# Layer-norm statistics and scale broadcast moved one round earlier in the four-engine schedule, with the gate, blend and SO steps reordered around them

A Trainium2 kernel in raw Bass, reviewed for correctness before it was run.

## The reference

~~~python
import numpy as np
import jax
import jax.numpy as jnp
def _softmax(x, axis=-1):
    return jax.nn.softmax(x, axis=axis)
def _gelu(x):
    return jax.nn.gelu(x, approximate=True)
def _silu(x):
    return jax.nn.silu(x)
def _sigmoid(x):
    return jax.nn.sigmoid(x)
def _layernorm(x, axis=-1, eps=1e-05):
    m = jnp.mean(x, axis=axis, keepdims=True)
    v = jnp.var(x, axis=axis, keepdims=True)
    return (x - m) / jnp.sqrt(v + eps)
def _scatter_add(tgt, idx, src, axis=0):
    return tgt.at[idx].add(src)
def _segment_sum(src, seg, n):
    return jax.ops.segment_sum(src, seg, n)
kernel_name = 'mk_cond_resid_d4_seqx_r2_c9856a'
def setup_inputs(seed: int=0):
    np.random.seed(seed)
    _w = jnp.asarray
    def _rec_inputs():
        import jax
        import jax.numpy as jnp
        _rk = jax.random.key(seed)
        x = -0.000125 + 0.9999 * jax.random.normal(jax.random.fold_in(_rk, 1), (4, 1024, 512), jnp.float32)
        _lenS = 1024 - jax.random.randint(jax.random.fold_in(_rk, 7), (4,), 0, max(1, 1024 // 4) + 1, jnp.int32)
        _lenS2 = 1024 - jax.random.randint(jax.random.fold_in(_rk, 8), (4,), 0, max(1, 1024 // 4) + 1, jnp.int32)
        itok_B_0_15 = jax.random.randint(jax.random.fold_in(_rk, 11), (4,), 0, 16, jnp.int32)
        itok_B_0_7 = jax.random.randint(jax.random.fold_in(_rk, 12), (4,), 0, 8, jnp.int32)
        condB_tauraws = -5.74692 + 0.777674 * jax.random.normal(jax.random.fold_in(_rk, 13), (4,), jnp.float32)
        cond_256 = -0.000235209 + 0.019331 * jax.random.normal(jax.random.fold_in(_rk, 14), (4, 128), jnp.float32)
        condB_bn2 = jnp.zeros((4,), jnp.float32)
        cond_1024 = -4.10585e-05 + 0.0199478 * jax.random.normal(jax.random.fold_in(_rk, 16), (4, 512), jnp.float32)
        return (x, itok_B_0_15, itok_B_0_7, condB_tauraws, cond_256, condB_bn2, cond_1024)
    x, itok_B_0_15, itok_B_0_7, condB_tauraws, cond_256, condB_bn2, cond_1024 = _rec_inputs()
    def _L0_cond_setup():
        import jax, jax.numpy as jnp
        import numpy as np
        B, N, DIM = (32, 512, 512)
        HID = 2048
        PART = 128
        OUT = 512
        SHARED = OUT - PART
        E = 16
        key = jax.random.key(seed)
        ks = jax.random.split(key, 8)
        s = 0.02
        return {'x': jax.random.normal(ks[0], (B, N, DIM), dtype=jnp.float32), 'indices': jax.random.randint(ks[1], (B,), 0, E, dtype=jnp.int64), 'fc1_w': jax.random.normal(ks[2], (HID, DIM), dtype=jnp.float32) * s, 'fc1_b': jnp.zeros((HID,), dtype=jnp.float32), 'fc2_w': jax.random.normal(ks[3], (SHARED, HID), dtype=jnp.float32) * s, 'fc2_b': jnp.zeros((SHARED,), dtype=jnp.float32), 'experts_w': jax.random.normal(ks[4], (E, PART, HID), dtype=jnp.float32) * s, 'experts_b': jnp.zeros((E, PART), dtype=jnp.float32)}
    _L0_cond_all = _L0_cond_setup()
    _L0_cond_in = {k: v for k, v in _L0_cond_all.items() if k in ('fc1_w', 'fc1_b', 'fc2_w', 'fc2_b', 'experts_w', 'experts_b')}
    del _L0_cond_all
    def _L1_cond_setup():
        import jax, jax.numpy as jnp
        import numpy as np
        S, O, H = (8, 512, 512)
        B, N = (32, 256)
        key = jax.random.key(seed)
        k1, k2, k3, k4 = jax.random.split(key, 4)
        x = jax.random.normal(k1, (B, N, H), dtype=jnp.float32)
        subject_id = jax.random.randint(k2, (B,), 0, S)
        wbound = jnp.sqrt(2.0 / 6.0) * jnp.sqrt(3.0 / H)
        weight = jax.random.uniform(k3, (S, O, H), minval=-wbound, maxval=wbound, dtype=jnp.float32)
        bbound = 1.0 / jnp.sqrt(H)
        bias = jax.random.uniform(k4, (S, O), minval=-bbound, maxval=bbound, dtype=jnp.float32)
        return {'x': x, 'subject_id': subject_id, 'weight': weight, 'bias': bias}
    _L1_cond_all = _L1_cond_setup()
    _L1_cond_in = {k: v for k, v in _L1_cond_all.items() if k in ('weight', 'bias')}
    del _L1_cond_all
    def _L2_cond_setup():
        import jax, jax.numpy as jnp
        import numpy as np
        import math
        B, T, E, D = (4, 1024, 512, 4)
        def _tau_init(t):
            a = 0.1 ** (1.0 / max(t - 1, 1))
            tt = -math.log(max(a, 1e-10))
            return math.log(math.exp(tt) - 1 + 1e-10)
        def causal_ema(b, tau_raw):
            alpha = jnp.exp(-jax.nn.softplus(tau_raw)).astype(b.dtype)
            def step(h, bt):
                h = alpha * h + bt
                return (h, h)
            h0 = jnp.zeros((b.shape[0], b.shape[2]), b.dtype)
            _, hs = jax.lax.scan(step, h0, jnp.swapaxes(b, 0, 1))
            return jnp.swapaxes(hs, 0, 1)
        key = jax.random.key(seed)
        ks = jax.random.split(key, 10)
        s = 0.02
        return {'x': jax.random.normal(ks[0], (B, T, E), jnp.float32), 'tau_ctx': jnp.float32(_tau_init(max(T // 2, 4))), 'tau_raws': jnp.array([_tau_init(max(T // 2 ** i, 2)) for i in range(D)], jnp.float32), 'Wg': jax.random.normal(ks[1], (E, 2 * E), jnp.float32) * s, 'bg': jnp.full((E,), -0.5, jnp.float32), 'Wn1': jax.random.normal(ks[2], (E // 4, E), jnp.float32) * s, 'bn1': jnp.zeros((E // 4,), jnp.float32), 'Wn2': jax.random.normal(ks[3], (D, E // 4), jnp.float32) * s, 'bn2': jnp.zeros((D,), jnp.float32), 'blend': jax.random.normal(ks[4], (D, E), jnp.float32) * s, 'Wsoma': jax.random.normal(ks[5], (E, E), jnp.float32) * s, 'bsoma': jnp.zeros((E,), jnp.float32), 'Wtemp': jax.random.normal(ks[6], (E, E), jnp.float32) * s, 'btemp': jnp.zeros((E,), jnp.float32), 'Wout': jax.random.normal(ks[7], (E, E), jnp.float32) * s, 'gamma': jnp.ones((E,), jnp.float32), 'beta': jnp.zeros((E,), jnp.float32)}
    _L2_cond_all = _L2_cond_setup()
    _L2_cond_in = {k: v for k, v in _L2_cond_all.items() if k in ('tau_ctx', 'Wg', 'bg', 'Wn1', 'bn1', 'Wsoma', 'bsoma', 'Wtemp', 'btemp', 'Wout', 'gamma', 'beta')}
    del _L2_cond_all
    def _L3_cond_setup():
        import jax, jax.numpy as jnp
        import numpy as np
        INPUT_DIM = 512
        OUTPUT_DIM = 512
        NUM_CATEGORIES = 16
        B, S = (32, 256)
        key = jax.random.key(seed)
        kx, kw, kb, ki = jax.random.split(key, 4)
        k = 1.0 / np.sqrt(INPUT_DIM)
        x = jax.random.normal(kx, (B, S, INPUT_DIM), dtype=jnp.float32)
        weight = jax.random.uniform(kw, (NUM_CATEGORIES, INPUT_DIM, OUTPUT_DIM), dtype=jnp.float32, minval=-k, maxval=k)
        bias = jax.random.uniform(kb, (NUM_CATEGORIES, OUTPUT_DIM), dtype=jnp.float32, minval=-k, maxval=k)
        emb_ids = jax.random.randint(ki, (B,), 0, NUM_CATEGORIES, dtype=jnp.int64)
        return {'x': x, 'emb_ids': emb_ids, 'weight': weight, 'bias': bias}
    _L3_cond_all = _L3_cond_setup()
    _L3_cond_in = {k: v for k, v in _L3_cond_all.items() if k in ('weight', 'bias')}
    del _L3_cond_all
    return {'x': x, 'itok_B_0_15': itok_B_0_15, 'itok_B_0_7': itok_B_0_7, 'condB_tauraws': condB_tauraws, 'cond_256': cond_256, 'condB_bn2': condB_bn2, 'cond_1024': cond_1024, 'L0_cond_fc1_w': _L0_cond_in['fc1_w'], 'L0_cond_fc1_b': _L0_cond_in['fc1_b'], 'L0_cond_fc2_w': _L0_cond_in['fc2_w'], 'L0_cond_fc2_b': _L0_cond_in['fc2_b'], 'L0_cond_experts_w': _L0_cond_in['experts_w'], 'L0_cond_experts_b': _L0_cond_in['experts_b'], 'L1_cond_weight': _L1_cond_in['weight'], 'L1_cond_bias': _L1_cond_in['bias'], 'L2_cond_tau_ctx': _L2_cond_in['tau_ctx'], 'L2_cond_Wg': _L2_cond_in['Wg'], 'L2_cond_bg': _L2_cond_in['bg'], 'L2_cond_Wn1': _L2_cond_in['Wn1'], 'L2_cond_bn1': _L2_cond_in['bn1'], 'L2_cond_Wsoma': _L2_cond_in['Wsoma'], 'L2_cond_bsoma': _L2_cond_in['bsoma'], 'L2_cond_Wtemp': _L2_cond_in['Wtemp'], 'L2_cond_btemp': _L2_cond_in['btemp'], 'L2_cond_Wout': _L2_cond_in['Wout'], 'L2_cond_gamma': _L2_cond_in['gamma'], 'L2_cond_beta': _L2_cond_in['beta'], 'L3_cond_weight': _L3_cond_in['weight'], 'L3_cond_bias': _L3_cond_in['bias']}
def reference(x, itok_B_0_15, itok_B_0_7, condB_tauraws, cond_256, condB_bn2, cond_1024, L0_cond_fc1_w, L0_cond_fc1_b, L0_cond_fc2_w, L0_cond_fc2_b, L0_cond_experts_w, L0_cond_experts_b, L1_cond_weight, L1_cond_bias, L2_cond_tau_ctx, L2_cond_Wg, L2_cond_bg, L2_cond_Wn1, L2_cond_bn1, L2_cond_Wsoma, L2_cond_bsoma, L2_cond_Wtemp, L2_cond_btemp, L2_cond_Wout, L2_cond_gamma, L2_cond_beta, L3_cond_weight, L3_cond_bias):
    import jax
    import jax.numpy as jnp
    def _L0_cond_ref(x, indices, fc1_w, fc1_b, fc2_w, fc2_b, experts_w, experts_b):
        import jax, jax.numpy as jnp
        import numpy as np
        B, N, DIM = (32, 512, 512)
        HID = 2048
        PART = 128
        OUT = 512
        SHARED = OUT - PART
        E = 16
        h = jax.nn.gelu(jnp.einsum('bnd,hd->bnh', x, fc1_w) + fc1_b, approximate=False)
        shared = jnp.einsum('bnh,sh->bns', h, fc2_w) + fc2_b
        We = experts_w[indices]
        be = experts_b[indices]
        expert_x = jnp.einsum('bnh,bph->bnp', h, We) + be[:, None, :]
        return jnp.concatenate([shared, expert_x], axis=-1)
    def _L1_cond_ref(x, subject_id, weight, bias):
        import jax, jax.numpy as jnp
        import numpy as np
        S, O, H = (8, 512, 512)
        B, N = (32, 256)
        W = weight[subject_id]
        b = bias[subject_id]
        y = jnp.einsum('bnh,boh->bno', x, W) + b[:, None, :]
        return y
    def _L2_cond_ref(x, tau_ctx, tau_raws, Wg, bg, Wn1, bn1, Wn2, bn2, blend, Wsoma, bsoma, Wtemp, btemp, Wout, gamma, beta):
        import jax, jax.numpy as jnp
        import numpy as np
        import math
        B, T, E, D = (4, 1024, 512, 4)
        def _tau_init(t):
            a = 0.1 ** (1.0 / max(t - 1, 1))
            tt = -math.log(max(a, 1e-10))
            return math.log(math.exp(tt) - 1 + 1e-10)
        def causal_ema(b, tau_raw):
            alpha = jnp.exp(-jax.nn.softplus(tau_raw)).astype(b.dtype)
            def step(h, bt):
                h = alpha * h + bt
                return (h, h)
            h0 = jnp.zeros((b.shape[0], b.shape[2]), b.dtype)
            _, hs = jax.lax.scan(step, h0, jnp.swapaxes(b, 0, 1))
            return jnp.swapaxes(hs, 0, 1)
        ctx = causal_ema(x, tau_ctx)
        gate_in = jnp.concatenate([x, ctx], axis=-1)
        wg = jax.nn.sigmoid(jnp.einsum('btc,ec->bte', gate_in, Wg) + bg)
        gated = x * wg
        h1 = jax.nn.gelu(jnp.einsum('btc,hc->bth', x, Wn1) + bn1, approximate=False)
        mod = 0.5 + jax.nn.sigmoid(jnp.einsum('bth,dh->btd', h1, Wn2) + bn2)
        traces = jax.vmap(lambda tau, m: causal_ema(gated * m[..., None], tau))(tau_raws, jnp.moveaxis(mod, -1, 0))
        blend_w = jax.nn.softmax(blend, axis=0)
        temporal = jnp.einsum('dbtc,dc->btc', traces, blend_w)
        gate = jax.nn.sigmoid(jnp.einsum('btc,ec->bte', temporal, Wtemp) + btemp)
        soma = jax.nn.gelu(jnp.einsum('btc,ec->bte', x, Wsoma) + bsoma, approximate=False)
        out = jnp.einsum('btc,ec->bte', soma * gate, Wout)
        mu = out.mean(-1, keepdims=True)
        var = out.var(-1, keepdims=True)
        return (out - mu) / jnp.sqrt(var + 1e-05) * gamma + beta
    def _L3_cond_ref(x, emb_ids, weight, bias):
        import jax, jax.numpy as jnp
        import numpy as np
        INPUT_DIM = 512
        OUTPUT_DIM = 512
        NUM_CATEGORIES = 16
        B, S = (32, 256)
        ids = emb_ids.reshape(-1).astype(jnp.int32)
        w = weight[ids]
        b = bias[ids]
        return jnp.einsum('bsi,bij->bsj', x, w) + b[:, None, :]
    x = x + _L0_cond_ref(x, itok_B_0_15, L0_cond_fc1_w, L0_cond_fc1_b, L0_cond_fc2_w, L0_cond_fc2_b, L0_cond_experts_w, L0_cond_experts_b)
    x = x + _L1_cond_ref(x, itok_B_0_7, L1_cond_weight, L1_cond_bias)
    x = x + _L2_cond_ref(x, L2_cond_tau_ctx, condB_tauraws, L2_cond_Wg, L2_cond_bg, L2_cond_Wn1, L2_cond_bn1, cond_256, condB_bn2, cond_1024, L2_cond_Wsoma, L2_cond_bsoma, L2_cond_Wtemp, L2_cond_btemp, L2_cond_Wout, L2_cond_gamma, L2_cond_beta)
    x = x + _L3_cond_ref(x, itok_B_0_15, L3_cond_weight, L3_cond_bias)
    return x
_drawn_inputs = setup_inputs
def setup_inputs(seed=0):
    import zlib
    import numpy as np
    out = dict(_drawn_inputs(seed))
    spreads = {'condB_bn2': (0.0, 2.0),
     'L0_cond_fc1_b': (0.0, 0.1),
     'L0_cond_fc2_b': (0.0, 0.1),
     'L0_cond_experts_b': (0.0, 0.1),
     'L2_cond_bg': (-0.5, 0.6),
     'L2_cond_bn1': (0.0, 2.0),
     'L2_cond_bsoma': (0.0, 0.1),
     'L2_cond_btemp': (0.0, 0.794),
     'L2_cond_gamma': (1.0, 0.2),
     'L2_cond_beta': (0.0, 0.1)}
    factors = {'condB_tauraws': 8.0,
     'cond_256': 8.0,
     'cond_1024': 24.949,
     'L2_cond_Wn1': 8.0,
     'L3_cond_bias': 3.974}
    for name, (base, spread) in spreads.items():
        noise = np.random.default_rng([zlib.crc32(name.encode()), seed]).standard_normal(out[name].shape)
        drawn = base * np.exp(spread * noise) if base else spread * noise
        out[name] = jnp.asarray(drawn.astype(out[name].dtype))
    for name, factor in factors.items():
        out[name] = (out[name] * factor).astype(out[name].dtype)
    return out
~~~

## The kernel before

This version passed the check below.

Parts that the change does not touch are left out, as marked.

~~~python
import numpy as np
import concourse.bass as bass
from concourse import mybir
from contextlib import ExitStack
F32 = mybir.dt.float32
F32R = mybir.dt.float32r
I32 = mybir.dt.int32
ALU = mybir.AluOpType
ACT = mybir.ActivationFunctionType
AX = mybir.AxisListType
P = 128
B, SEQ, DIM = 4, 1024, 512
HID, EXPERTS, SUBJECTS = 2048, 16, 8
TAUS = 4
TOK = 512
HALVES = SEQ // TOK
NT = B * HALVES
KC = DIM // P
HC = HID // P
SH = KC - 1
KIB = 1024
SMALL = dict(fc1_b=HC, fc2_b=KC - 1, taus=1 + TAUS, blend=KC * TAUS, wn2=TAUS, bn1=1, bn2=1, bg=KC, bsoma=KC,
             btemp=KC, gamma=KC, beta=KC)
def build(nc, x, tok16, tok8, small, fc1_w, fc2_w, exp_w, exp_b, l1_w, l1_b, wg, wn1, wsoma, wtemp, wout,
          l3_w, l3_b, out):
    x2_dram = nc.dram_tensor("x2_dram", [NT, P, KC, TOK], F32, kind="Internal").ap()
    mod_dram = nc.dram_tensor("mod_dram", [NT, TAUS, TOK], F32, kind="Internal").ap()
    ctx = ExitStack()
    with ctx:
# ... lines 30 to 38 left out
        def sem(name):
            return ctx.enter_context(nc.semaphore(name))
        NB = KC + SH + 1
        CHUNK_KIB = 2 * NB * P * 4 // KIB
# ... lines 43 to 76 left out
        small_sb = const("small_sb", sum(SMALL.values()))
        at = dict(zip(SMALL, np.cumsum([0] + list(SMALL.values())).tolist()))
        (fc1_b_sb, fc2_b_sb, tau_sb, blend_sb, wn2_sb, bn1_sb, bn2_sb, bg_sb, bsoma_sb, btemp_sb, gamma_sb,
         beta_sb) = [small_sb[:, at[k]:at[k] + n] for k, n in SMALL.items()]
# ... lines 81 to 93 left out
        bank = [ctx.enter_context(nc.psum_tensor(f"bank{i}", [P, TOK], F32)) for i in range(8)]
        acc = bank[0:KC]
        RING_A = bank[KC:8]
# ... lines 97 to 114 left out
        s_x1lo = sem("s_x1lo")
        s_x2 = sem("s_x2")
        s_x2st = sem("s_x2st")
        s_xt = [sem(f"s_xt{s}") for s in range(3)]
        s_l3w = sem("s_l3w")
        s_w3hi = sem("s_w3hi")
        s_w3lo = sem("s_w3lo")
        s_cst = sem("s_cst")
        s_chain = sem("s_chain")
        s_exp = sem("s_exp")
        s_id = sem("s_id")
        s_pe = {k: sem("s_pe_" + k) for k in
                ("L1", "N1", "SO", "MO", "WG", "TE", "OU", "SS", "RB", "L3")}
        s_x2hi = sem("s_x2hi")
        s_x2lo = sem("s_x2lo")
        s_ctx = sem("s_ctx")
        s_ctxl = sem("s_ctxl")
        s_ctxhi = sem("s_ctxhi")
        s_ctxlo = sem("s_ctxlo")
        s_h1 = sem("s_h1")
        s_soma = sem("s_soma")
        s_mod = sem("s_mod")
        s_mst = sem("s_mst")
        s_mld = sem("s_mld")
        s_wgt = sem("s_wgt")
        s_gated = sem("s_gated")
        s_drive = sem("s_drive")
        s_trace = sem("s_trace")
        s_tracel = sem("s_tracel")
        s_blend0 = sem("s_blend0")
        s_blend = sem("s_blend")
        s_temphi = sem("s_temphi")
        s_templo = sem("s_templo")
        s_gate = sem("s_gate")
        s_spk = sem("s_spk")
        s_spkhi = sem("s_spkhi")
        s_spklo = sem("s_spklo")
        s_o = sem("s_o")
        s_sq = sem("s_sq")
        s_ssq = sem("s_ssq")
        s_std = sem("s_std")
        s_rstd = sem("s_rstd")
        s_diag = sem("s_diag")
        s_z = sem("s_z")
        s_x3 = sem("s_x3")
        s_x3hi = sem("s_x3hi")
        s_x3lo = sem("s_x3lo")
        s_y = sem("s_y")
        s_out = [sem(f"s_out{c}") for c in range(KC)]
        class Waits:
            def __init__(self, eng):
                self.eng, self.seen = eng, {}
            def __call__(self, s, value):
                if value > self.seen.get(s.name, 0):
                    self.seen[s.name] = value
                    self.eng.wait_ge(s, value)
        UNITS = NT * HC
        CONST_UNIT = HC + 10
        L1_UNIT = 5
        SPLIT_UNIT = HC - KC
        STAGES = []
        def stage_weights(parts, hi, lo, unit, free=None, center=False):
            STAGES.append((parts, hi, lo, unit, free, center))
            return len(STAGES)
        def blocks(n):
            return lambda st: st[:, :].rearrange("p (c n) -> p c n", n=P)[:, n[0]:n[1], :]
        def whole(st):
            return st[:, :]
        fc1_staged, fc2_staged, exp_staged, l1_staged = {}, {}, {}, {}
        for j in range(HC):
            unit = j - 2 if j >= 2 else -1
            fc1_staged[j] = stage_weights([(blocks((0, KC)), lambda e, s, j=j: fc1_w[j])],
                                          wa[:, j, 0, 0:KC, :], wa[:, j, 1, 0:KC, :], unit)
            fc2_staged[j] = stage_weights(
                [(blocks((0, SH)), lambda e, s, j=j: fc2_w[j]),
                 (blocks((SH, KC)), lambda e, s, j=j: exp_w[bass.ds(e[0], 1), :, j:j + 1, :]
                  .rearrange("e p a n -> p (e a) n"))],
                wa[:, j, 0, KC:NB, :], wa[:, j, 1, KC:NB, :], unit)
        for b in range(B):
            if b:
                for q in range(0, HC, KC):
                    t = HALVES * b - 1
                    n = stage_weights([(blocks((0, KC)), lambda e, s, b=b, q=q:
                                        exp_w[bass.ds(e[b], 1), :, q:q + KC, :].rearrange("e p a n -> p (e a) n"))],
                                      wa[:, q:q + KC, 0, NB - 1, :], wa[:, q:q + KC, 1, NB - 1, :],
                                      HC * t + q + KC + 3, (s_fc2, HC * t + q + KC))
                    for j in range(q, q + KC):
                        exp_staged[b, j] = n
            for c in range(KC):
                l1_staged[b] = stage_weights(
                    [(whole, lambda e, s, b=b, c=c: l1_w[bass.ds(s[b], 1), :, c:c + 1, :]
                      .rearrange("e p c n -> p (e c n)"))],
                    l1_hl[:, c, 0, :], l1_hl[:, c, 1, :],
                    HALVES * HC * b + L1_UNIT + KC + c if b else HC - 2 + c,
                    (s_pe["L1"], KC * HALVES * b) if b else None)
        b_staged = {}
        for name, dram, hl, kib, n_in in (("WG", wg, wg_hl, 32, 2 * KC), ("N1", wn1, wn1_hl, 64, 1),
                                          ("SO", wsoma, wsoma_hl, 96, KC), ("TE", wtemp, wtemp_hl, 184, KC),
                                          ("OU", wout, wout_hl, 112, KC)):
            for c in range(n_in):
                chunk = kib // CHUNK_KIB + c // 2
                src = lambda e, s, d=dram, c=c: d[:, c, :]
                if name == "N1":
                    hi, lo = [hl[:, a, :, :].rearrange("p c n -> p (c n)") for a in range(2)]
                    src = lambda e, s, d=dram: d.rearrange("p c n -> p (c n)")
                else:
                    hi, lo = hl[:, c, 0, :], hl[:, c, 1, :]
                unit, free = UNITS - HC + chunk + 3, (s_fc2, UNITS - HC + chunk + 1)
                if name == "TE":
                    free = (s_pe["L1"], KC * NT)
                if name in ("TE", "OU"):
                    unit = UNITS + 2 + (c if name == "TE" else KC + c) // 2
                b_staged[name, c] = stage_weights([(whole, src)], hi, lo, unit, free, center=name == "OU")
            b_staged[name] = b_staged[name, n_in - 1]
        staged_count, loaded = [0, 0], []
        for n, entry in enumerate(STAGES):
            staged_count[n % 2] += 16 * len(entry[0])
            loaded.append((s_st[n % 2], staged_count[n % 2]))
        centered = [n for n, entry in enumerate(STAGES) if entry[5]]
        split_behind = {}
        for n, entry in enumerate(STAGES):
            split_behind.setdefault(entry[3], []).append(n)
        assert [n for u in sorted(split_behind) for n in split_behind[u]] == list(range(len(STAGES)))
        assert max(u for u in split_behind if u < UNITS + 2) == UNITS
        CHUNKS = dict(L1=KC, N1=1, SO=KC, MO=1, WG=KC, TE=KC, OU=KC, SS=1, RB=1, L3=KC)
        LAG = dict(N1=0, MO=0, WG=0, SO=0, TE=1, OU=1, SS=2, RB=2, L3=2)
        READ = dict(L1=s_x2, N1=s_h1, SO=s_soma, MO=s_mod, WG=s_gated, TE=s_spk, SS=s_std, RB=s_z, L3=s_y)
        def chunk_read(k, i, m):
            if k == "fc1":
                return s_hlo, i + 1
            if k == "fc2":
                return s_x1, KC * i + m + 1
            if k == "OU":
                return (s_ssq, SH * i + m) if m else (s_sq, KC * i + 1)
            return READ[k], KC * (i + 1) if k == "RB" else CHUNKS[k] * i + m + 1
        def blended(q):
            n, d = divmod(q, TAUS)
            return (s_blend, (TAUS - 1) * n + d) if d else (s_blend0, n + 1)
        def chunks(k, ms=None):
            return [(k, LAG[k], m) for m in (range(CHUNKS[k]) if ms is None else ms)]
        def four(k, lag):
            return [(k, lag, m) for m in range(KC)]
        def rounds(steps, behind, first, last=None):
            had = set(first).union(*behind.values())
            order = list(first)
            for r in range(1, NT + 2):
                order += [(k, r - lag, m) for k, lag, m in (last if last and r == NT + 1 else steps)
                          if 0 <= r - lag < NT and (k, r - lag, m) not in had]
            return order
        LAST = NT - 1
        PE_A = {UNITS - 4: [("N1", 0, 0)], UNITS - 3: [("MO", 0, 0)]}
        for m in range(KC):
            PE_A[UNITS - 2 + m] = [("WG", 0, m)]
        PE_ORDER = rounds(
            chunks("N1") + [("WX", 0, 0)] + chunks("MO") + chunks("TE", [0]) + chunks("SS") + chunks("TE", [1]) +
            chunks("RB") + chunks("TE", [2, 3]) + [("WX", 0, 1), ("WX", 0, 2)] + chunks("WG") + chunks("OU") +
            chunks("L3") + chunks("SO"),
            PE_A, four("L1", LAST) + chunks("SO"))
        ACT_A = {UNITS - 5: [("X2H", 0, 0), ("X2H", 0, 1)],
                 UNITS - 4: [("X2H", 0, 2), ("X2H", 0, 3), ("CTXH", 0, 0), ("CTXH", 0, 1)],
                 UNITS - 3: [("N1", 0, 0), ("CTXH", 0, 2), ("CTXH", 0, 3)],
                 UNITS - 2: [("MO", 0, 0)],
                 UNITS - 1: [("WG", 0, 0), ("BL", 0, 0)],
                 UNITS: [("WG", 0, 1), ("BL", 0, 1), ("WG", 0, 2)] + four("X1H", LAST) + [("WG", 0, 3)]}
        ACT_ORDER = rounds(
            chunks("N1") + chunks("MO") + chunks("TE", [0]) + chunks("SS") + chunks("TE", [1, 2, 3]) +
            four("CTXH", 0) + four("SPKH", 1) + [("WG", 0, 0), ("BL", 0, 0)] + four("W3H", 2) +
            [("WG", 0, 1), ("WG", 0, 2), ("BL", 0, 1), ("WG", 0, 3)] + four("X3H", 2) +
            [("OU", 1, 0), ("BL", 0, 2), ("OU", 1, 1), ("OU", 1, 2), ("OU", 1, 3), ("BL", 0, 3),
             ("TEMPH", 0, 0), ("TEMPH", 0, 1), ("TEMPH", 0, 2), ("SO", 0, 0), ("TEMPH", 0, 3)] +
            chunks("SO", [1, 2, 3]) + four("X2H", -1),
            ACT_A,
            [("BL", 0, 2), ("ST TE", 0, 0), ("ST TE", 0, 1), ("SO", 0, 0), ("BL", 0, 3)] + chunks("SO", [1, 2, 3]) + [("ST TE", 0, 2), ("ST TE", 0, 3)] +
            four("X2H", 1) + four("TEMPH", 0) + [("N1", 1, 0)] + four("CTXH", 1) +
            [("MO", 1, 0), ("ST OU", 0, 0), ("ST OU", 0, 1)] + four("TE", 0) + [("ST OU", 0, 2), ("ST OU", 0, 3)])
        V_A = {UNITS - 5: [("X2L", 0, 0), ("X2L", 0, 1)],
               UNITS - 4: [("X2L", 0, 2), ("X2L", 0, 3), ("CTX", 0, 0)],
               UNITS - 3: [("CTX", 0, 1)],
               UNITS - 1: [("WG", 0, 0)],
               UNITS: [("WG", 0, 1)] + four("X1", LAST) + four("X1L", LAST)}
        V_ORDER = rounds(
            [("SS", 2, 0), ("SPK", 1, 0), ("SPK", 1, 1), ("Z", 2, 0), ("Z", 2, 1), ("X3", 2, 0), ("Z", 2, 2),
             ("X3", 2, 1), ("Z", 2, 3), ("X3", 2, 2), ("X3", 2, 3), ("SPK", 1, 2), ("SPK", 1, 3),
             ("CTX", 0, 0), ("CTX", 0, 1)] + four("SPKL", 1) + [("WG", 0, 0)] + four("W3L", 2) +
            [("WG", 0, 1)] + four("X3L", 2) + [("WG", 0, 2), ("OU", 1, 0), ("WG a", 0, 3), ("L3", 2, 0),
             ("L3", 2, 1), ("WG b", 0, 3), ("L3", 2, 2), ("WG c", 0, 3), ("L3", 2, 3)] +
            four("TEMPL", 0) + four("X2L", -1),
            V_A,
            [("WG", 0, 2)] + four("L1", LAST) + [("ST TE", 0, 0), ("ST TE", 0, 1), ("WG a", 0, 3),
             ("WG b", 0, 3), ("WG c", 0, 3), ("ST TE", 0, 2),
             ("ST TE", 0, 3)] + four("X2L", 1) + four("TEMPL", 0) + [("CTX", 1, 0), ("CTX", 1, 1),
             ("ST OU", 0, 0), ("ST OU", 0, 1)] + four("SPK", 0) + [("ST OU", 0, 2), ("ST OU", 0, 3)],
            [("SS", 2, 0), ("Z", 2, 0), ("Z", 2, 1), ("X3", 2, 0), ("Z", 2, 2), ("X3", 2, 1), ("X3L", 2, 0),
             ("Z", 2, 3), ("X3", 2, 2), ("X3L", 2, 1), ("X3", 2, 3), ("X3L", 2, 2), ("X3L", 2, 3)] +
            four("L3", 2))
        bank_of, before, holder = {}, {}, [None] * 8
        def take(key, n):
            bank_of[key], before[key], holder[n] = bank[n], holder[n], key
        ring = []
        for u in range(UNITS + 2):
            t, j = divmod(u, HC)
            if u < UNITS:
                ring.append(("fc1", u, 0))
            if 0 < t < NT and L1_UNIT <= j < L1_UNIT + KC:
                ring.append(("L1", t - 1, j - L1_UNIT))
            ring += PE_A.get(u, [])
        for n, key in enumerate(ring):
            take(key, KC + n % KC)
        for n in range(KC):
            holder[n] = ("fc2", NT - 1, n)
        in_turn = list(range(KC)) + [KC + (len(ring) + q) % KC for q in range(KC)]
        turn, begun = 0, set()
        for k, i, m in PE_ORDER:
            key = ("WG" if k == "WX" else k, i, m)
            if key in bank_of:
                begun.discard(key)
                continue
            while holder[in_turn[turn % 8]] in begun:
                turn += 1
            take(key, in_turn[turn % 8])
            turn += 1
            if k == "WX":
                begun.add(key)
        block = ctx.enter_context(nc.Block())
        @block.sync
        def _(eng):
            wait = Waits(eng)
            def load_part(n, part):
                columns_of, source = STAGES[n][0][part]
                eng.dma_start(columns_of(stage[n % 2]), source(expert, subject)).then_inc(s_st[n % 2], 16)
            def load_stage(n):
                wait(s_stlo, n - 1)
                for part in range(len(STAGES[n][0])):
                    load_part(n, part)
            expert = subject = None
            eng.dma_start(idx[0:1, 0:B], tok16).then_inc(s_idx, 16)
            eng.dma_start(idx[0:1, B:2 * B], tok8).then_inc(s_idx, 16)
            load_part(0, 0)
            for c in range(KC):
                eng.dma_start(x_raw[0][:, c, :], x[0, :, c, :]).then_inc(s_x0[c], 16)
            load_part(1, 0)
            wait(s_idx, 32)
            expert = [nc.sync.value_load(idx[0:1, b:b + 1], min_val=0, max_val=EXPERTS - 1) for b in range(B)]
            subject = [nc.sync.value_load(idx[0:1, B + b:B + b + 1], min_val=0, max_val=SUBJECTS - 1)
                       for b in range(B)]
            load_part(1, 1)
            def load_x(t):
                if t >= 2:
                    wait(s_x2st, 16 * (t - 1))
                eng.dma_start(x_raw[t % 2][:, :, :], x[t]).then_inc(s_xld[t % 2], 16)
            def store_x2(t):
                wait(s_x2, KC * (t + 1))
                eng.dma_start(x2_dram[t], x_raw[t % 2][:, :, :]).then_inc(s_x2st, 16)
            def load_xt_part(i, c):
                eng.dma_start(xt[i % 3][:, c, :], x2_dram[i, :, c, :]).then_inc(s_xt[i % 3], 16)
            def load_xt(i):
                if i == 0:
                    wait(s_x2st, 16 * (NT - 1))
                elif i == 1:
                    wait(s_pe["L1"], KC * NT)
                else:
                    wait(s_x2st, 16 * NT)
                for c in range(KC):
                    load_xt_part(i, c)
            def load_l3w(b):
                if b:
                    wait(s_pe["L3"], KC * HALVES * b)
                else:
                    wait(s_fc2, UNITS - HC + 2)
                eng.dma_start(l3w_raw[:, :, 1, :], l3_w[bass.ds(expert[b], 1), :, :, :]
                              .rearrange("e p c n -> p (e c) n")).then_inc(s_l3w, 16)
            transfers = [(STAGES[n - 2][3], lambda n=n: load_stage(n)) for n in range(2, len(STAGES))]
            transfers.append((3, lambda: load_x(1)))
            for t in range(NT - 1):
                done = HC * (t + 1) + L1_UNIT + KC
                transfers.append((done, lambda t=t: store_x2(t)))
                if t + 2 < NT:
                    transfers.append((done + 0.5, lambda t=t: load_x(t + 2)))
            transfers.append((UNITS - HC + L1_UNIT + KC + 0.5, lambda: load_xt(0)))
            transfers.append((UNITS - HC + L1_UNIT + KC + 0.6, lambda: load_l3w(0)))
            transfers.append((UNITS + 1, lambda: load_xt(1)))
            transfers.append((UNITS + 1.5, lambda: store_x2(NT - 1)))
            transfers.append((UNITS + 2.5, lambda: load_xt(2)))
            for _, transfer in sorted(transfers, key=lambda v: v[0]):
                transfer()
            for r in range(NT + 2):
                i = r - LAG["L3"]
                if i < 0:
                    continue
                if i % HALVES == HALVES - 1 and i + 1 < NT:
                    load_l3w((i + 1) // HALVES)
                for c in range(KC):
                    wait(s_y, KC * i + c + 1)
                    eng.dma_start(out[i, :, c, :], xt[i % 3][:, c, :]).then_inc(s_out[c], 16)
                    if c and i + 3 < NT:
                        wait(s_out[c - 1], 16 * (i + 1))
                        load_xt_part(i + 3, c - 1)
                if i + 3 < NT:
                    wait(s_out[KC - 1], 16 * (i + 1))
                    load_xt_part(i + 3, KC - 1)
            for c in range(KC):
                wait(s_out[c], 16 * NT)
            wait(s_x2st, 16 * NT)
        @block.gpsimd
        def _(eng):
            wait = Waits(eng)
            eng.dma_start(small_sb[:, :], small).then_inc(s_small, 16)
            eng.memset(ident[:, :], 0.0).then_inc(s_id, 1)
            wait(s_id, 1)
            eng.affine_select(out=ident[:, :], in_=ident[:, :], compare_op=ALU.not_equal, fill=1.0, base=0,
                              pattern=[[-1, P]], channel_multiplier=1).then_inc(s_id, 1)
            wait(s_idx, 32)
            expert = [nc.gpsimd.value_load(idx[0:1, b:b + 1], min_val=0, max_val=EXPERTS - 1) for b in range(B)]
            subject = [nc.gpsimd.value_load(idx[0:1, B + b:B + b + 1], min_val=0, max_val=SUBJECTS - 1)
                       for b in range(B)]
            for b in range(B):
                eng.dma_start(exp_b_sb[:, b:b + 1], exp_b[bass.ds(expert[b], 1), :].rearrange("e p -> p e")
                              ).then_inc(s_pick, 16)
# ... lines 433 to 449 left out
        def _(eng):
# ... lines 451 to 462 left out
            def x_hi(t, c):
# ... lines 464 to 467 left out
                if t >= 2:
                    wait(s_pe["L1"], KC * (t - 1))
                eng.activation(x_hl[t % 2][:, 0, c, :], x_raw[t % 2][:, c, :], ACT.Copy).then_inc(s_xhi, 1)
            def x1_hi(t, c):
# ... lines 472 to 474 left out
            def x2_hi(i, c):
                wait(s_xt[i % 3], 16 * KC * (i // 3 + 1))
                if i:
                    wait(s_pe["SO"], KC * i)
                else:
                    wait(s_fc2, UNITS - HC + 4)
                eng.activation(x2_hl[:, 0, c, :], xt[i % 3][:, c, :], ACT.Copy).then_inc(s_x2hi, 1)
            def step(k, i, m):
                if k == "X2H":
                    return x2_hi(i, m)
                if k == "X1H":
                    return x1_hi(i, m)
                if k[:2] == "ST":
                    return stage_hi(b_staged[k[3:], m] - 1)
                n = CHUNKS.get(k, KC) * i + m
                if k in CHUNKS:
                    ps = bank_of[k, i, m]
                    wait(s_pe[k], n + 1)
                if k == "SS":
                    if i:
                        wait(s_rstd, i)
                    eng.activation(std[:, :], ps[:, 0:TOK // P], ACT.Sqrt, bias=eps_sb[:, 0:1],
                                   scale=1.0 / DIM).then_inc(s_std, 1)
                elif k == "CTXH":
                    wait(s_ctx, n + 1)
                    if i:
                        wait(s_pe["WG"], KC * i)
                    else:
                        wait(s_pe["L1"], KC * (NT - 1))
                    if i >= 2:
                        wait(s_x3, KC * (i - 1))
                    eng.activation(ctx_hi[:, m, :], ctx_raw[:, m, :], ACT.Copy).then_inc(s_ctxhi, 1)
                elif k == "N1":
                    if i:
                        wait(s_mst, 16 * i)
                    else:
                        wait(s_fc2, UNITS - HC + 9)
                    if i > 2:
                        wait(s_pe["L3"], KC * (i - 2))
                    eng.activation(h1[:, :], ps[:, :], ACT.Gelu, bias=bn1_sb[:, 0:1]).then_inc(s_h1, 1)
                elif k == "MO":
                    eng.activation(mod_row[0:TAUS, :], ps[0:TAUS, :], ACT.Tanh, bias=bn2_sb[0:TAUS, 0:1],
                                   scale=0.5).then_inc(s_mod, 1)
                elif k == "WG":
                    eng.activation(ps[:, :], ps[:, :], ACT.Tanh, bias=bg_sb[:, m:m + 1],
                                   scale=0.5).then_inc(s_wgt, 1)
                elif k == "TEMPH":
                    wait(s_x2st, 16 * NT)
                    wait(*blended(TAUS * n + TAUS - 1))
                    if i:
                        wait(s_pe["OU"], KC * i)
                    eng.activation(ts_hi[:, m, :], temporal[:, m, :], ACT.Copy).then_inc(s_temphi, 1)
                elif k == "TE":
                    eng.activation(ps[:, :], ps[:, :], ACT.Tanh, bias=btemp_sb[:, m:m + 1],
                                   scale=0.5).then_inc(s_gate, 1)
                elif k == "SPKH":
                    wait(s_spk, n + 1)
                    wait(s_pe["TE"], KC * (i + 1))
                    eng.activation(ts_hi[:, m, :], soma[:, m, :], ACT.Copy).then_inc(s_spkhi, 1)
                elif k == "SO":
                    if i:
                        wait(s_pe["OU"], KC * i)
                    eng.activation(soma[:, m, :], ps[:, :], ACT.Gelu,
                                   bias=bsoma_sb[:, m:m + 1]).then_inc(s_soma, 1)
                elif k == "OU":
                    wait(s_pe["WG"], KC * min(i + 2, NT))
                    eng.activation(o_sb[:, m, :], ps[:, :], ACT.Copy).then_inc(s_o, 1)
                    wait(s_o, n + 1)
                    if m == 0 and i:
                        wait(s_pe["SS"], i)
                    eng.activation(sumsq[:, :] if m == 0 else ps[:, :], ps[:, :], ACT.Square).then_inc(s_sq, 1)
                elif k == "BL":
                    wait(s_trace, TAUS * n + 1)
                    if i:
                        wait(s_pe["TE"], KC * i)
                    eng.activation(temporal[:, m, :], drive[TAUS * n % 2][:, :], ACT.Identity,
                                   scale=blend_sb[:, TAUS * m:TAUS * m + 1]).then_inc(s_blend0, 1)
                elif k == "W3H":
                    if i % HALVES == 0:
                        wait(s_l3w, 16 * (i // HALVES + 1))
                        eng.activation(l3w_hl[:, m, 0, :], l3w_raw[:, m, 1, :], ACT.Copy).then_inc(s_w3hi, 1)
                elif k == "X3H":
                    wait(s_x3, n + 1)
                    wait(s_pe["WG"], KC * min(i + 3, NT))
                    if i:
                        wait(s_pe["L3"], KC * i)
                    eng.activation(x3_hi[m][:, :], xt[i % 3][:, m, :], ACT.Copy).then_inc(s_x3hi, 1)
            stage_hi(0)
# ... lines 563 to 593 left out
        def _(eng):
# ... lines 595 to 622 left out
            def l1(t, m):
                bank_free(("L1", t, m))
                ps = bank_of["L1", t, m]
                wait(s_stlo, l1_staged[t // HALVES])
                wait(s_x1lo, KC * (t + 1))
                for c in range(KC):
                    mm = split_product(ps[:, :], l1_hl[:, c, 0, m * P:(m + 1) * P],
                                       l1_hl[:, c, 1, m * P:(m + 1) * P], x_hl[t % 2][:, 0, c, :],
                                       x_hl[t % 2][:, 1, c, :], c == 0, c == KC - 1)
                mm.then_inc(s_pe["L1"], 1)
            def split_terms(k, i, m, cs):
                n_in = 2 * KC if k == "WG" else KC
                for c in cs:
                    if k == "N1":
                        w_hi, w_lo = wn1_hl[:, 0, c, :], wn1_hl[:, 1, c, :]
                    else:
                        w_hl = dict(WG=wg_hl, SO=wsoma_hl, TE=wtemp_hl, OU=wout_hl, L3=l3w_hl)[k]
                        w_hi, w_lo = w_hl[:, c, 0, m * P:(m + 1) * P], w_hl[:, c, 1, m * P:(m + 1) * P]
                    if k == "TE":
                        wait(s_templo, KC * i + c + 1)
                        v_hi, v_lo = ts_hi[:, c, :], temporal_lo[:, c, :]
                    elif k == "OU":
                        wait(s_spklo, KC * i + c + 1)
                        v_hi, v_lo = ts_hi[:, c, :], spikes_lo[:, c, :]
                    elif k == "L3":
                        wait(s_x3lo, KC * i + c + 1)
                        v_hi, v_lo = x3_hi[c][:, :], x3_lo[c][:, :]
# ... lines 650 to 658 left out
            def step(k, i, m):
                b = i // HALVES
                if k == "WX":
                    wait(s_stlo, b_staged["WG"])
                    bank_free(("WG", i, m))
                    split_terms("WG", i, m, range(KC))
                    return
                ps = bank_of[k, i, m]
                if k == "WG" and ("WX", i, m) in PE_ORDER:
                    split_terms(k, i, m, range(KC, 2 * KC)).then_inc(s_pe[k], 1)
                    return
                if k == "L3":
                    wait(s_w3lo, KC * (b + 1))
                if k == "L3" and i == NT - 1:
                    if m == 0:
                        for a in range(KC):
# ... lines 675 to 680 left out
                    return
                if k == "L1":
                    l1(i, m)
                    return
                bank_free((k, i, m))
                if k in b_staged:
                    wait(s_stlo, b_staged[k])
                    split_terms(k, i, m, range(2 * KC if k == "WG" else KC)).then_inc(s_pe[k], 1)
                elif k == "MO":
                    wait(s_h1, i + 1)
                    eng.matmul(ps[0:TAUS, :], wn2_sb, h1[:, :], start=True, stop=True).then_inc(s_pe[k], 1)
                elif k == "SS":
                    wait(s_cst, 1)
                    wait(s_ssq, SH * (i + 1))
# ... lines 695 to 697 left out
                    mm.then_inc(s_pe[k], 1)
                elif k == "RB":
                    for q in range(TOK // P):
                        wait(s_diag, (TOK // P) * i + q + 1)
                        mm = eng.matmul(ps[:, q * P:(q + 1) * P], ones[:, :], diag[:, q, :],
                                        start=True, stop=True)
                    mm.then_inc(s_pe[k], 1)
                elif k == "L3":
                    split_terms(k, i, m, range(KC)).then_inc(s_pe[k], 1)
            for u in range(UNITS + 2):
# ... lines 708 to 719 left out
        def _(eng):
# ... lines 721 to 755 left out
            def x2_of(t, m):
                ps = bank_of["L1", t, m]
                wait(s_pe["L1"], KC * t + m + 1)
                b = t // HALVES
                xr = x_raw[t % 2][:, m, :]
# ... lines 761 to 789 left out
            def step(k, i, m):
# ... lines 791 to 793 left out
                n = KC * i + m
                if k == "L1":
                    x2_of(i, m)
                elif k == "X1":
                    x1_of(i, m)
                elif k == "X1L":
                    x1_lo(i, m)
                elif k[:2] == "ST":
                    stage_lo(b_staged[k[3:], m] - 1)
                elif k == "X2L":
                    x2_lo(i, m)
                elif k == "SS":
                    wait(s_std, i + 1)
                    eng.reciprocal(rstd[:, :], std[:, :]).then_inc(s_rstd, 1)
                    wait(s_rstd, i + 1)
                    wait(s_id, 2)
                    if i:
                        wait(s_pe["L3"], KC * i)
                    for q in range(TOK // P):
                        eng.tensor_scalar(diag[:, q, :], ident[:, :], rstd[:, q:q + 1], None, ALU.mult
                                          ).then_inc(s_diag, 1)
                elif k == "Z":
                    wait(s_pe["RB"], i + 1)
                    wait(s_o, n + 1)
                    eng.scalar_tensor_tensor(o_sb[:, m, :], o_sb[:, m, :], gamma_sb[:, m:m + 1],
                                             bank_of["RB", i, 0][:, :], ALU.mult, ALU.mult).then_inc(s_z, 1)
                elif k == "X3":
                    wait(s_z, n + 1)
                    eng.scalar_tensor_tensor(xi[:, m, :], o_sb[:, m, :], beta_sb[:, m:m + 1], xi[:, m, :],
                                             ALU.add, ALU.add).then_inc(s_x3, 1)
                elif k == "X3L":
                    wait(s_x3hi, n + 1)
                    if m == KC - 1:
                        wait(s_mst, 16 * min(i + 3, NT))
                    low_part(x3_lo[m][:, :], xi[:, m, :], x3_hi[m][:, :]).then_inc(s_x3lo, 1)
                elif k == "W3L":
                    if i % HALVES == 0:
                        wait(s_w3hi, KC * b + m + 1)
                        low_part(l3w_hl[:, m, 1, :], l3w_raw[:, m, 1, :], l3w_hl[:, m, 0, :]).then_inc(s_w3lo, 1)
                elif k == "CTX":
                    def context_of(c):
                        start = 0.0
# ... lines 836 to 851 left out
                    else:
                        wait(s_pe["L1"], KC * (NT - 1))
                    if i > 2:
                        wait(s_pe["L3"], KC * (i - 2))
                    for half in (context_of, keep_last, context_lo):
                        half(2 * m)
                        half(2 * m + 1)
                elif k == "SPK":
                    wait(s_gate, n + 1)
                    wait(s_soma, n + 1)
                    eng.scalar_tensor_tensor(soma[:, m, :], bank_of["TE", i, m][:, :], 1.0, soma[:, m, :],
                                             ALU.add, ALU.mult).then_inc(s_spk, 1)
                elif k == "SPKL":
                    wait(s_spkhi, n + 1)
                    low_part(spikes_lo[:, m, :], soma[:, m, :], ts_hi[:, m, :]).then_inc(s_spklo, 1)
                elif k[:2] == "WG":
# ... lines 868 to 919 left out
                    if k in ("WG", "WG c"):
                        trace_of(3)
                        blend_of(2)
                        blend_of(3)
                elif k == "OU":
                    for m in range(KC):
                        n = KC * i + m
# ... lines 927 to 929 left out
                        if m:
                            eng.tensor_tensor(sumsq[:, :], bank_of[k, i, m][:, :], sumsq[:, :], ALU.add
                                              ).then_inc(s_ssq, 1)
                elif k == "TEMPL":
                    wait(s_temphi, n + 1)
                    low_part(temporal_lo[:, m, :], temporal[:, m, :], ts_hi[:, m, :]).then_inc(s_templo, 1)
                elif k == "L3":
                    wait(s_pe["L3"], n + 1)
                    eng.scalar_tensor_tensor(xi[:, m, :], bank_of[k, i, m][:, :],
                                             l3_b_sb[:, b * KC + m:b * KC + m + 1], xi[:, m, :],
# ... lines 940 to 976 left out
def kernel(x, itok_B_0_15, itok_B_0_7, condB_tauraws, cond_256, condB_bn2, cond_1024, L0_cond_fc1_w,
# ... lines 978 to 988 left out
    def columns(v):
        return v.reshape(-1, P).T
    packed = dict(
        fc1_b=columns(a(L0_cond_fc1_b)),
        fc2_b=columns(a(L0_cond_fc2_b)),
# ... lines 994 to 1025 left out
    for name, v in data.items():
        arrays["in_" + name] = np.ascontiguousarray(v)
        args.append(nc.dram_tensor("in_" + name, v.shape, mybir.dt.from_np(v.dtype), kind="ExternalInput").ap())
    args.append(nc.dram_tensor("out", [NT, P, KC, TOK], F32, kind="ExternalOutput").ap())
# ... lines 1030 to 1034 left out
~~~

## The change

The change takes the layer-norm reduction (SS) and the reciprocal-deviation broadcast (RB) out of the start of round i+2 and puts them at the end of round i+1, right after the tile's OU product and the older tile's L3. The next round can then open with Z and X3 at once, with no chain through PE, ACT and VectorE in front of them. On VectorE the three-part gate step moves from chunk 2's successor to chunk 2 itself, so that its first part fills the time before L3. CTX is moved ahead of SPK, and ACT's CTXH, TE, SO, BL and TEMPH steps are reordered to match.

~~~diff
--- before.py
+++ after.py
@@ -236,9 +236,9 @@
             split_behind.setdefault(entry[3], []).append(n)
         assert [n for u in sorted(split_behind) for n in split_behind[u]] == list(range(len(STAGES)))
         assert max(u for u in split_behind if u < UNITS + 2) == UNITS
         CHUNKS = dict(L1=KC, N1=1, SO=KC, MO=1, WG=KC, TE=KC, OU=KC, SS=1, RB=1, L3=KC)
-        LAG = dict(N1=0, MO=0, WG=0, SO=0, TE=1, OU=1, SS=2, RB=2, L3=2)
+        LAG = dict(N1=0, MO=0, WG=0, SO=0, TE=1, OU=1, SS=1, RB=1, L3=2)
         READ = dict(L1=s_x2, N1=s_h1, SO=s_soma, MO=s_mod, WG=s_gated, TE=s_spk, SS=s_std, RB=s_z, L3=s_y)
         def chunk_read(k, i, m):
             if k == "fc1":
                 return s_hlo, i + 1
@@ -265,25 +265,25 @@
         PE_A = {UNITS - 4: [("N1", 0, 0)], UNITS - 3: [("MO", 0, 0)]}
         for m in range(KC):
             PE_A[UNITS - 2 + m] = [("WG", 0, m)]
         PE_ORDER = rounds(
-            chunks("N1") + [("WX", 0, 0)] + chunks("MO") + chunks("TE", [0]) + chunks("SS") + chunks("TE", [1]) +
-            chunks("RB") + chunks("TE", [2, 3]) + [("WX", 0, 1), ("WX", 0, 2)] + chunks("WG") + chunks("OU") +
-            chunks("L3") + chunks("SO"),
+            chunks("N1") + [("WX", 0, 0)] + chunks("MO") + chunks("TE") + [("WX", 0, 1), ("WX", 0, 2)] +
+            chunks("WG") + chunks("OU") + chunks("L3") + chunks("SS") + chunks("SO", [0, 1, 2]) + chunks("RB") +
+            chunks("SO", [3]),
             PE_A, four("L1", LAST) + chunks("SO"))
         ACT_A = {UNITS - 5: [("X2H", 0, 0), ("X2H", 0, 1)],
                  UNITS - 4: [("X2H", 0, 2), ("X2H", 0, 3), ("CTXH", 0, 0), ("CTXH", 0, 1)],
                  UNITS - 3: [("N1", 0, 0), ("CTXH", 0, 2), ("CTXH", 0, 3)],
                  UNITS - 2: [("MO", 0, 0)],
                  UNITS - 1: [("WG", 0, 0), ("BL", 0, 0)],
                  UNITS: [("WG", 0, 1), ("BL", 0, 1), ("WG", 0, 2)] + four("X1H", LAST) + [("WG", 0, 3)]}
         ACT_ORDER = rounds(
-            chunks("N1") + chunks("MO") + chunks("TE", [0]) + chunks("SS") + chunks("TE", [1, 2, 3]) +
-            four("CTXH", 0) + four("SPKH", 1) + [("WG", 0, 0), ("BL", 0, 0)] + four("W3H", 2) +
-            [("WG", 0, 1), ("WG", 0, 2), ("BL", 0, 1), ("WG", 0, 3)] + four("X3H", 2) +
-            [("OU", 1, 0), ("BL", 0, 2), ("OU", 1, 1), ("OU", 1, 2), ("OU", 1, 3), ("BL", 0, 3),
-             ("TEMPH", 0, 0), ("TEMPH", 0, 1), ("TEMPH", 0, 2), ("SO", 0, 0), ("TEMPH", 0, 3)] +
-            chunks("SO", [1, 2, 3]) + four("X2H", -1),
+            chunks("N1") + chunks("MO") + [("CTXH", 0, 0), ("CTXH", 0, 1), ("TE", 1, 0), ("CTXH", 0, 2),
+             ("CTXH", 0, 3)] + chunks("TE", [1, 2, 3]) + four("SPKH", 1) + [("WG", 0, 0), ("BL", 0, 0)] +
+            four("W3H", 2) + [("WG", 0, 1), ("WG", 0, 2), ("BL", 0, 1), ("WG", 0, 3)] + four("X3H", 2) +
+            chunks("OU") + [("BL", 0, 2)] + chunks("SS") + [("SO", 0, 0), ("SO", 0, 1), ("TEMPH", 0, 0),
+             ("TEMPH", 0, 1), ("SO", 0, 2), ("SO", 0, 3), ("BL", 0, 3), ("TEMPH", 0, 2)] + four("X2H", -1) +
+            [("TEMPH", 0, 3)],
             ACT_A,
             [("BL", 0, 2), ("ST TE", 0, 0), ("ST TE", 0, 1), ("SO", 0, 0), ("BL", 0, 3)] + chunks("SO", [1, 2, 3]) + [("ST TE", 0, 2), ("ST TE", 0, 3)] +
             four("X2H", 1) + four("TEMPH", 0) + [("N1", 1, 0)] + four("CTXH", 1) +
             [("MO", 1, 0), ("ST OU", 0, 0), ("ST OU", 0, 1)] + four("TE", 0) + [("ST OU", 0, 2), ("ST OU", 0, 3)])
@@ -292,20 +292,18 @@
                UNITS - 3: [("CTX", 0, 1)],
                UNITS - 1: [("WG", 0, 0)],
                UNITS: [("WG", 0, 1)] + four("X1", LAST) + four("X1L", LAST)}
         V_ORDER = rounds(
-            [("SS", 2, 0), ("SPK", 1, 0), ("SPK", 1, 1), ("Z", 2, 0), ("Z", 2, 1), ("X3", 2, 0), ("Z", 2, 2),
-             ("X3", 2, 1), ("Z", 2, 3), ("X3", 2, 2), ("X3", 2, 3), ("SPK", 1, 2), ("SPK", 1, 3),
-             ("CTX", 0, 0), ("CTX", 0, 1)] + four("SPKL", 1) + [("WG", 0, 0)] + four("W3L", 2) +
-            [("WG", 0, 1)] + four("X3L", 2) + [("WG", 0, 2), ("OU", 1, 0), ("WG a", 0, 3), ("L3", 2, 0),
-             ("L3", 2, 1), ("WG b", 0, 3), ("L3", 2, 2), ("WG c", 0, 3), ("L3", 2, 3)] +
-            four("TEMPL", 0) + four("X2L", -1),
+            [("Z", 2, 0), ("Z", 2, 1), ("X3", 2, 0), ("Z", 2, 2), ("X3", 2, 1), ("Z", 2, 3), ("X3", 2, 2),
+             ("X3", 2, 3), ("CTX", 0, 0), ("CTX", 0, 1)] + four("SPK", 1) + four("SPKL", 1) + [("WG", 0, 0)] +
+            four("W3L", 2) + [("WG", 0, 1)] + four("X3L", 2) + [("OU", 1, 0), ("WG a", 0, 2)] + four("L3", 2) +
+            [("SS", 1, 0), ("WG b", 0, 2), ("WG c", 0, 2), ("WG", 0, 3)] + four("TEMPL", 0) + four("X2L", -1),
             V_A,
-            [("WG", 0, 2)] + four("L1", LAST) + [("ST TE", 0, 0), ("ST TE", 0, 1), ("WG a", 0, 3),
-             ("WG b", 0, 3), ("WG c", 0, 3), ("ST TE", 0, 2),
+            [("WG a", 0, 2), ("WG b", 0, 2), ("WG c", 0, 2)] + four("L1", LAST) +
+            [("ST TE", 0, 0), ("ST TE", 0, 1), ("WG", 0, 3), ("ST TE", 0, 2),
              ("ST TE", 0, 3)] + four("X2L", 1) + four("TEMPL", 0) + [("CTX", 1, 0), ("CTX", 1, 1),
              ("ST OU", 0, 0), ("ST OU", 0, 1)] + four("SPK", 0) + [("ST OU", 0, 2), ("ST OU", 0, 3)],
-            [("SS", 2, 0), ("Z", 2, 0), ("Z", 2, 1), ("X3", 2, 0), ("Z", 2, 2), ("X3", 2, 1), ("X3L", 2, 0),
+            [("Z", 2, 0), ("Z", 2, 1), ("X3", 2, 0), ("Z", 2, 2), ("X3", 2, 1), ("X3L", 2, 0),
              ("Z", 2, 3), ("X3", 2, 2), ("X3L", 2, 1), ("X3", 2, 3), ("X3L", 2, 2), ("X3L", 2, 3)] +
             four("L3", 2))
         bank_of, before, holder = {}, {}, [None] * 8
         def take(key, n):
~~~

## The check

The check is the build for the chip, then a run in the instruction-level simulator with its race detector on. The run must end, and the outputs must be finite and agree with the reference within bounds. The ways it can end:

A. it passes
B. a data race: two accesses to the same memory (SBUF, PSUM or DRAM) that nothing orders, a PSUM bank conflict among them
C. a semaphore race: a wait that different increments can meet, or an increment or clear that is not ordered with a wait and can change what the wait sees
D. deadlock or hang: instructions wait on each other for ever, whether the build finds the cycle, the simulator stops, or the run times out
E. NaN or inf turns up in an output or on the way
F. wrong values: finite, but they differ from the reference by more than the check allows
G. a read of memory that was never written or still holds another tile's data, or an access out of bounds
H. the build refuses the kernel: no space, an operand or instruction that the hardware rules do not allow, or a check of the builder such as low-precision accumulation
I. the chip stops the program with an error

## The review, before the run

Bank assignment is derived from `PE_ORDER`, so it changes with the order and is checked first.

**PSUM banks in one round r ≥ 2, first take at turn s.**
- N1 takes s, WX0 s+1, MO s+2, TE0–3 s+3..s+6, WX1 s+7 and WX2 s+8.
- `("WG",r,0..2)` are already in `bank_of`, so they only leave `begun`.
- WG3 takes s+9, with `begun` empty and no skip from there on.
- OU0–3 take s+10..s+13 and L3 0–3 take s+14..s+17. SS takes s+18, SO0–2 s+19..s+21, RB s+22 and SO3 s+23.

L3 chunk 3 is the eighth take after WG3, so it gets WG3's bank: `before["L3", r-2, 3] = ("WG", r, 3)`. `bank_free` is left out, but `chunk_read` gives the release condition: `READ["WG"]` is `s_gated` at `CHUNKS[k] * i + m + 1`, which is 4r+4.

**Least trusted place: VectorE's order around L3.** The new steady list is `("OU",1,0), ("WG a",0,2)] + four("L3", 2) + [("SS",1,0), ("WG b",0,2), ("WG c",0,2), ("WG",0,3)]`.

At r = 2:
- PE, before L3(0,3), waits for `s_gated` ≥ 12, the gated product of WG(2,3).
- VectorE at L3(0,3) executes `wait(s_pe["L3"], n + 1)` with n = 3, so it needs `s_pe["L3"]` ≥ 4.
- WG(2,3) comes four steps later in VectorE's own in-order list, so its increment cannot be issued.
- PE stops with `s_pe["L3"]` = 3. VectorE stops at 4, with `s_gated` at most 11.
- ACT stops at SS(1), because PE's SS(1) stands behind L3. Sync then waits for `s_y`.

This is a closed cycle. Nothing else increments `s_gated` for chunk 3, unless the omitted WG lines gate a chunk ahead, which nothing shown suggests.

The old order also put L3 3 in WG3's bank: one skip at WX1, WG3 at s+12, L3 3 at s+20. There VectorE ran `("WG a",0,3)` before any L3 step, so the bank was released in time. Moving the split to chunk 2 keeps L3 2 safe (WG2's bank) and strands L3 3.

**Round 1 does not stop.**
- There is no L3, and SO2(1) takes WG3(1)'s bank.
- VectorE reaches WG3(1) after SS(0), which needs PE SS(0), issued earlier.
- ACT's BL2(1) precedes its SS(0) and needs trace 0 of chunk 2. That is fine if "WG a" produces it. If "WG b" does, the run would stop already here.
- BL3 follows SO3; SO3 needs RB(0) and OU1's bank, both available.

**Checked and found safe.**
- `sumsq`: ACT's chunk 0 waits `s_pe["SS"]` ≥ i, and PE SS waits `s_ssq` ≥ 3(i+1).
- `std`: ACT waits `s_rstd` ≥ i before overwriting it.
- `diag`: writes for i ≥ 1 wait `s_pe["L3"]` ≥ 4i, which also puts RB(i-1) behind them. For i = 0, `s_std` follows PE SS(0), which follows WG(1).
- RB's bank: TE3 of the next round takes it in the steady state and waits `s_z` ≥ 4(i+1). Z now opens VectorE's round.
- `o_sb`: OU still waits for WG(i+1), and CTXH(i) still waits `s_x3` ≥ 4(i-1).
- CTX before SPK: CTX does not depend on TE, so ACT's CTXH before TE closes no loop.
- Coverage: SS and RB still occur once per tile, the last in round 8. The final VectorE list rightly drops SS.
- Numerics, shapes and layouts are untouched.

**Chances.** A 0.04, B 0.02, C 0.01, D 0.90, E 0.005, F 0.01, G 0.005, H 0.01, I 0.00.

Forecast: D

## The result

The version deadlocked.

~~~text
DeadlockException: Deadlock detected!
simulate(): machine quiescent with 35 timeline(s) still parked — deadlock:
  core 0 I-10451: parked on SemWait { wait: SyncWait { sync_type: semaphore, id: 145, ant_name: Some("s_pe_L3"), wait_mode: sem_ge_imm, wait_value: Some(4), wait_reg: None }, receive_overhead_ns: 7 }
  core 0 I-10453: parked on DeviceAcquire { device: Engine { engine: DVE, component: WAIT_STAGE }, role: OTHER, parts: DeviceParts { mask: 65535, mode: 0 } }
  core 0 I-10455: parked on DeviceAcquire { device: Engine { engine: DVE, component: WAIT_STAGE }, role: OTHER, parts: DeviceParts { mask: 65535, mode: 0 } }
  core 0 I-10456: parked on DeviceAcquire { device: Engine { engine: DVE, component: WAIT_STAGE }, role: OTHER, parts: DeviceParts { mask: 65535, mode: 0 } }
  core 0 I-10457: parked on DeviceAcquire { device: Engine { engine: DVE, component: WAIT_STAGE }, role: OTHER, parts: DeviceParts { mask: 65535, mode: 0 } }
  core 0 I-10458: parked on DeviceAcquire { device: Engine { engine: DVE, component: WAIT_STAGE }, role: OTHER, parts: DeviceParts { mask: 65535, mode: 0 } }
  core 0 I-10460: parked on DeviceAcquire { device: Engine { engine: DVE, component: WAIT_STAGE }, role: OTHER, parts: DeviceParts { mask: 65535, mode: 0 } }
  core 0 I-2021: parked on SemWait { wait: SyncWait { sync_type: semaphore, id: 143, ant_name: Some("s_pe_SS"), wait_mode: sem_ge_imm, wait_value: Some(2), wait_reg: None }, receive_overhead_ns: 4 }
  core 0 I-601: parked on SemWait { wait: SyncWait { sync_type: semaphore, id: 180, ant_name: Some("s_y"), wait_mode: sem_ge_imm, wait_value: Some(4), wait_reg: None }, receive_overhead_ns: 0 }
  core 0 I-7017: parked on DeviceAcquire { device: Engine { engine: PE, component: WAIT_STAGE }, role: OTHER, parts: DeviceParts { mask: 65535, mode: 0 } }
  core 0 I-7017: parked on SemWait { wait: SyncWait { sync_type: semaphore, id: 158, ant_name: Some("s_gated"), wait_mode: sem_ge_imm, wait_value: Some(12), wait_reg: None }, receive_overhead_ns: 29 }
  core 0 I-7018: parked on DeviceAcquire { device: Engine { engine: PE, component: WAIT_STAGE }, role: OTHER, parts: DeviceParts { mask: 65535, mode: 0 } }
  core 0 I-7019: parked on DeviceAcquire { device: Engine { engine: PE, component: WAIT_STAGE }, role: OTHER, parts: DeviceParts { mask: 65535, mode: 0 } }
  core 0 I-7020: parked on DeviceAcquire { device: Engine { engine: PE, component: WAIT_STAGE }, role: OTHER, parts: DeviceParts { mask: 65535, mode: 0 } }
[cut]
~~~

## The repair

A later version passed the same check. Against the failing version:

~~~diff
--- before.py
+++ after.py
@@ -314,31 +314,34 @@
             if u < UNITS:
                 ring.append(("fc1", u, 0))
             if 0 < t < NT and L1_UNIT <= j < L1_UNIT + KC:
                 ring.append(("L1", t - 1, j - L1_UNIT))
             ring += PE_A.get(u, [])
         for n, key in enumerate(ring):
             take(key, KC + n % KC)
         for n in range(KC):
             holder[n] = ("fc2", NT - 1, n)
-        in_turn = list(range(KC)) + [KC + (len(ring) + q) % KC for q in range(KC)]
-        turn, begun = 0, set()
+        waiting = list(range(KC)) + [KC + (len(ring) + q) % KC for q in range(KC)]
+        begun = set()
         for k, i, m in PE_ORDER:
             key = ("WG" if k == "WX" else k, i, m)
             if key in bank_of:
                 begun.discard(key)
-                continue
-            while holder[in_turn[turn % 8]] in begun:
-                turn += 1
-            take(key, in_turn[turn % 8])
-            turn += 1
-            if k == "WX":
-                begun.add(key)
+                n = holder.index(key)
+            else:
+                late = [n for n in waiting if holder[n] in begun or
+                        k in ("L3", "SS", "SO", "RB") and holder[n][0] == "WG" and holder[n][2] == KC - 1]
+                n = next(n for n in waiting if n not in late)
+                take(key, n)
+                if k == "WX":
+                    begun.add(key)
+            waiting.remove(n)
+            waiting.append(n)
         block = ctx.enter_context(nc.Block())
         @block.sync
         def _(eng):
             wait = Waits(eng)
             def load_part(n, part):
                 columns_of, source = STAGES[n][0][part]
                 eng.dma_start(columns_of(stage[n % 2]), source(expert, subject)).then_inc(s_st[n % 2], 16)
             def load_stage(n):
                 wait(s_stlo, n - 1)
~~~

## Why

The cycle is between PE and VectorE in round 2, over one PSUM bank. Count that round's takes from turn s, with eight banks:

- N1 takes s, WX0 s+1, MO s+2, TE0 to TE3 s+3 to s+6, WX1 s+7 and WX2 s+8.
- WG0 to WG2 are already in `bank_of`, so WG3 takes s+9.
- OU0 to OU3 take s+10 to s+13, and L3 0 to 3 take s+14 to s+17.

Since s+17 and s+9 are the same bank, L3(0,3) must first see WG(2,3) read. `chunk_read` returns `READ["WG"]`, that is `s_gated`, at 4·2 + 3 + 1 = 12.

In PE's code order, L3(0,3) comes after WG(2,3) and before SS(1). In VectorE's code order the new line runs `("OU",1,0), ("WG a",0,2)`, then `four("L3", 2)`, then `("SS",1,0)`, `("WG b",0,2), ("WG c",0,2), ("WG",0,3)`. VectorE's L3(0,3) therefore stands before its WG(2,3).

- PE, at L3(0,3), waits for `s_gated` 12, which only VectorE's later WG(2,3) step can give.
- VectorE, at L3(0,3), waits for `s_pe["L3"]` 4, which only PE's L3(0,3) can give.

The tool prints these values: `s_pe_L3` at 4 with work queued behind it on DVE, and `s_gated` at 12 with work queued behind it on PE. The other two waits follow. `s_pe_SS` at 2 is ACT's SS(1), behind L3 on PE. `s_y` at 4 is sync waiting to store tile 0, chunk 3. Sync had passed `s_y` 3, so L3 chunks 0 to 2 were done. Chunk 2 uses WG2's bank, so "WG a" does raise `s_gated` for its chunk.

The old order put L3 3 in WG3's bank too (s+20 and s+12), but VectorE ran `("WG a",0,3)` before any L3 step. Moving the split to chunk 2 removed that. The bank coincidence predates the change, so moving SS and RB did not create it.

The clause that cures the fault is in the repair's `late` list: `k in ("L3", "SS", "SO", "RB") and holder[n][0] == "WG" and holder[n][2] == KC - 1`. L3 3 may no longer take WG3's bank; by hand count it takes OU0's. Its release is then `s_sq` at 5 from ACT's OU(1), which does not depend on VectorE's L3. One edge of the cycle is gone and the code of the waits is untouched, so this is a cure.

By hand count, not run:

- The move from `turn` to the `waiting` list does not suffice alone. After OU the list starts with the banks of WG0, WG1, WG2 and WG3, so L3 3 would meet WG3 again.
- The list keeps a skipped bank at its front, so "SS" must be excluded too. PE's SS(1) would otherwise wait for WG(2,3), which stands behind VectorE's SS(1), which needs `s_std` from that same SS.
- "SO" and "RB" close no such cycle in the lines shown. In round 1 of the failing version SO2 already held WG3's bank, and the run got past it.

The evidence does not settle whether the clause added to the old `turn` loop would have sufficed, nor whether the new order is faster. The tool's list is cut.

## On a chip

The chip would hang too, and the run would end in a timeout. The code makes PE and VectorE wait for each other's later instructions, and the Trainium skill's page "Debugging Trainium Hangs" lists unsatisfiable semaphore waits as a cause of kernel hangs. The skill's page "TensorE: Matmul & The Clock Gate" gives strict FIFO for VectorE and program order for matmuls, so no VectorE instruction and no matmul can step past its wait.

## The review in hindsight

The review named the cycle, the trip and both wait values. The deciding step was to rebuild the bank assignment from `PE_ORDER`. "L3 chunk 3 is the eighth take after WG3" gave the hidden edge from L3(0,3) to `s_gated` 12. Setting that edge against VectorE's own list, where `("WG",0,3)` now stands after `four("L3", 2)`, closed the cycle. Counting the old order as well showed why the same shared bank had been harmless there.

One point was left open: "If "WG b" does, the run would stop already here", about BL2 in round 1. The run settles it. ACT was parked at SS(1) in round 2, which its list places after that round's BL2, so BL2 did not block. The caveat about omitted WG lines that might gate a chunk ahead is settled too, because `s_gated` never reached 12.

## What to carry to other kernels

When banks are handed out by rotation over one engine's order, each reuse can add a wait that no order list shows. After any reordering, compute which chunk held the bank before each product, and check that the reader which releases it stands earlier in its own engine's list than any step that waits, directly or through another engine, for the new product. Do this for the reader's list as well as the producer's: here the colliding bank pair was unchanged and only VectorE's order made it fatal.
